# A change to a kernel

A Trainium2 kernel in raw Bass. Each change is traced through the code before it is run; then its result is given, and at the end why.

## The inputs

The reference program's inputs, by name, type and shape:

~~~text
x: float32 [3125, 256]
src: int32 [53125]
dst: int32 [53125]
L0_gnn_w: float32 [1]
L0_gnn_W1: float32 [64, 256]
L0_gnn_W2: float32 [32, 64]
L0_gnn_W3: float32 [256, 32]
L0_mix_Wq: float32 [256, 256]
L0_mix_Wkv: float32 [512, 256]
L0_mix_Wproj: float32 [256, 256]
L0_mix_bproj: float32 [256]
L0_ffn_router_w: float32 [8, 256]
L0_ffn_w1: float32 [8, 256, 256]
L0_ffn_b1: float32 [8, 256]
L0_ffn_w2: float32 [8, 256, 256]
L0_ffn_b2: float32 [8, 256]
~~~

## The kernel

This version passes the check below. Parts that the changes do not touch are left out, as marked.

~~~python
from contextlib import ExitStack
import concourse.bass as bass
import concourse.mybir as mybir
from concourse.alu_op_type import AluOpType as ALU
F32, F16, BF16 = mybir.dt.float32, mybir.dt.float16, mybir.dt.bfloat16
F32R = mybir.dt.float32r
I32, U32 = mybir.dt.int32, mybir.dt.uint32
ACT = mybir.ActivationFunctionType
AX_X = mybir.AxisListType.X
N, D = 3125, 256
NE = 53125
TP = 125
NT = N // TP
J = 5
G = NT // J
EC = NE // TP
P = 128
H1, H2 = 64, 32
NX = 8
HD = 32
NH = D // HD
EPS = 1e-5
MAGIC = 12582912.0
# ... lines 24 to 30 stand in the diff
GT = TP // W
CODE = 16384
KW = 126
BLOCKS = [(0, 4), (4, 8), (8, 12), (12, 16), (16, 20), (20, 24), (24, 25)]
NBLK = len(BLOCKS)
HALF_TILES = 12
MC = 31
ROUT = [(0, 2), (2, 7), (7, 12), (12, 17), (17, 22), (22, 25)]
NR = len(ROUT)
BEHIND = 3
# ... lines 41 to 51 stand in the diff
    codes = nc.dram_tensor("codes", (NE, 1), F32, kind="Internal").ap()
    xs = nc.dram_tensor("xs", (RR + (P - TP) * NT, ROW), F32, kind="Internal").ap()
    xs_next = nc.dram_tensor("xs_next", (RR, WIDE), F32, kind="Internal").ap()
    with ExitStack() as ctx:
        def sb(name, shape, dt=F32):
            return ctx.enter_context(nc.sbuf_tensor(name, shape, dt))
        def sem(name):
            return ctx.enter_context(nc.semaphore(name))
        bank = [ctx.enter_context(nc.psum_tensor(f"bank{i}", [P, 512], F32)) for i in range(8)]
        agg = bank[0:3]
        lg_ps = bank[3]
        m0, m1, h0, h1 = bank[4:8]
        y0, y1, spare = bank[0:3]
        spread_ps, mix_ps = h0, h1
# ... lines 66 to 72 stand in the diff
            def __init__(self, name, words):
                self.t, self.at, self.words = sb(name, [P, words]), 0, words
            def restart(self, at=0):
                self.at = at
                return self
            def take(self, rows, n, dt=F32):
                words = n if dt in (F32, I32) else (n + 1) // 2
                v = self.t[0:rows, self.at:self.at + words]
                self.at += words
                assert self.at <= self.words
                return v if dt == F32 else v.bitcast(dt)[:, 0:n]
        rows = sb("rows", [P, NT, ROW])
        xb = rows[0:TP, :, 0:D]
# ... lines 86 to 105 left out
        assert r.at <= adjT_at + NT * P
# ... lines 107 to 109 left out
        assert r.at <= adjT_at - 2
# ... lines 111 to 114 left out
        x2 = r.take(TP, 3 * J * D).rearrange("p (s j d) -> p s j d", s=3, j=J)
# ... lines 116 to 118 left out
        to_row = r.take(P, NCH, I32)
        past = r.take(1, 2 * MC * NX).rearrange("p (r c x) -> p r c x", r=2, c=MC)
        passed_by = r.take(1, MC * NX).rearrange("p (c x) -> p c x", c=MC)
# ... lines 122 to 127 stand in the diff
        spill_t = r.take(TP, NT + 1, BF16)[:, 0:NT]
        spill_dst = r.take(TP, 1, I32)
        spill_rhs = r.take(TP, N + 1, BF16)[:, 0:N]
# ... lines 131 to 167 left out
        ones = sb("ones", [TP, P])
# ... lines 169 to 171 left out
        iota_x = sb("iota_x", [TP, J, NX])
# ... lines 173 to 175 left out
        epsc = sb("epsc", [TP, 1])
        warm = sb("warm", [TP, 1])
        ones16 = sb("ones16", [P, P], BF16)
        before = sb("before", [TP, TP], BF16)
        token_of = sb("token_of", [TP, NT])
        base = sb("base", [TP, 2 * NX])
        null = sb("null", [P, WIDE])
# ... lines 183 to 189 left out
        list_row = sb("list_row", [1, 2, NX + 1])
# ... lines 191 to 210 left out
        ksum = sb("ksum", [P, 2])
        ksum_of = sb("ksum_of", [P, 2, NH])
        den = sb("den", [TP, 2, 2 * NH])
# ... lines 214 to 236 stand in the diff
        ends = sb("ends", [1, 2, NX])
        expert_i = sb("expert_i", [1, 2 * MC], I32)
        row_of = sb("row_of", [1, 2 * MC], I32)
        need_of = sb("need_of", [1, MC], I32)
        edges_in, z_in, gnn_in, q_in, kv_in, mix_in, ffn_in = map(sem, (
            "edges_in", "z_in", "gnn_in", "q_in", "kv_in", "mix_in", "ffn_in"))
        x_in = [sem(f"x_in{g}") for g in range(G)]
        pool_set, pool_step, iotas_set, eps_set, dve_step, act_step = map(sem, (
            "pool_set", "pool_step", "iotas_set", "eps_set", "dve_step", "act_step"))
        stats_done, std_done, shift_done, xn_done, xn_added, bp_added = map(sem, (
            "stats_done", "std_done", "shift_done", "xn_done", "xn_added", "bp_added"))
        t1_ready, t1_copied, zk_ready, z_copied, q_read, q_ready, k_read = map(sem, (
            "t1_ready", "t1_copied", "zk_ready", "z_copied", "q_read", "q_ready", "k_read"))
        k_done, qp_done, ctx_used, ctx_ready, ctx_copied, ksum_done, ctx_turned, ctx_back = map(sem, (
            "k_done", "qp_done", "ctx_used", "ctx_ready", "ctx_copied", "ksum_done", "ctx_turned", "ctx_back"))
        heads_ready, heads_masked, mout_ready, mout_done = map(sem, (
            "heads_ready", "heads_masked", "mout_ready", "mout_done"))
        zstep, zparts_done, ztab_stored = map(sem, ("zstep", "zparts_done", "ztab_stored"))
        codes_done, codes_stored, diag_done, first_ready, row_done, rows_landed, start_done = map(sem, (
            "codes_done", "codes_stored", "diag_done", "first_ready", "row_done", "rows_landed", "start_done"))
        wins_landed = [sem(f"wins_landed{b}") for b in range(NB)]
        rows_in = [sem(f"rows_in{b}") for b in range(NB)]
        value_done, held_done, held_ready, turned, keys_done, spill_known = map(sem, (
            "value_done", "held_done", "held_ready", "turned", "keys_done", "spill_known"))
        pad_zeroed, wident_done, koh_done, loh_done, chunk_ready, adj_done = map(sem, (
            "pad_zeroed", "wident_done", "koh_done", "loh_done", "chunk_ready", "adj_done"))
        turned_in = [sem(f"turned_in{s}") for s in range(2)]
        summed, agg_ready = map(sem, ("summed", "agg_ready"))
        den_ready, den_inv, widened, den_spread, qn_done, mix_ready, mix_added = map(sem, (
            "den_ready", "den_inv", "widened", "den_spread", "qn_done", "mix_ready", "mix_added"))
        spill_copied, spill_landed, spill_step, spill_ready, spill_summed = map(sem, (
            "spill_copied", "spill_landed", "spill_step", "spill_ready", "spill_summed"))
        h1_done, h1_dve, g2_ready, h2_act, h2_dve = map(sem, ("h1_done", "h1_dve", "g2_ready", "h2_act", "h2_dve"))
        w_in, b2_in, b2_step, b2_done, rows_set, null_set, nulls_stored = map(sem, (
            "w_in", "b2_in", "b2_step", "b2_done", "rows_set", "null_set", "nulls_stored"))
        g3_ready, x2_done, stats2_done, var2_done, std2_done, shift2_done, tk_done = map(sem, (
            "g3_ready", "x2_done", "stats2_done", "var2_done", "std2_done", "shift2_done", "tk_done"))
        t3_ready, tkT_done, lg_ready, lg_read, diff_done, ex_done, oh_done, pos_ready, pos_read = map(sem, (
# ... lines 275 to 280 stand in the diff
        xt_ready, xT_done, w_copied, hid_ready, gelu_done, y_ready, ys_done = map(sem, (
            "xt_ready", "xT_done", "w_copied", "hid_ready", "gelu_done", "y_ready", "ys_done"))
        passed, restored, below_done = sem("passed"), sem("restored"), sem("below_done")
# ... lines 284 to 288 left out
        def quad_of(tile):
            g = [lo <= tile < hi for lo, hi in ROUT].index(True)
            j = tile - ROUT[g][0]
            return slice(j % 3 * H2, (j % 3 + 1) * H2), max(2 * g - 1, 0) + j // 3
        def copies_to(g):
            return sum(3 if hi - lo == J else 2 for lo, hi in ROUT[:g])
        def h2_at(lo, hi, step=1):
            return h2T.rearrange("p (s n) -> p s n", n=TP)[:, lo:hi:step, :]
        def ps_at(ps, lo, hi, step=1):
            return ps[:, 0:4 * TP].rearrange("p (s n) -> p s n", n=TP)[:, lo:hi:step, :]
# ... lines 299 to 307 left out
        def _(sp):
            def load_x(g):
                tiles = a["x"].rearrange("(g t p) d -> g p t d", p=TP, g=G)[g]
                sp.dma_start(xb[0:112, g * J:(g + 1) * J, :], tiles[0:112]).then_inc(x_in[g], 16)
                sp.dma_start(xb[112:TP, g * J:(g + 1) * J, :], tiles[112:TP]).then_inc(x_in[g], 16)
            for g in range(3):
                load_x(g)
            sp.dma_start(src, a["src"].rearrange("(p c) -> p c", p=TP)).then_inc(edges_in, 16)
            sp.dma_start(dst[:], a["dst"].rearrange("(p c) -> p c", p=TP)).then_inc(edges_in, 16)
            for g in range(3, G):
                load_x(g)
            sp.dma_start(wself[:], a["w"].rearrange("(a b) -> a b", a=1).to_broadcast([TP, 1])).then_inc(gnn_in, 16)
            sp.dma_start(w2g[0:H1, :], a["W2T"]).then_inc(gnn_in, 16)
            sp.dma_start(w2g[H1:2 * H1, :], a["W2T"]).then_inc(gnn_in, 16)
            for q in range(3):
                sp.dma_start(w3g[q * H2:(q + 1) * H2, :], a["W3T"]).then_inc(gnn_in, 16)
            sp.dma_start(b2own[:], a["b2"].rearrange("e (q f) -> (e q) f", f=NX * D // P)).then_inc(b2_in, 16)
            sp.dma_start(bp[:], a["bp"].rearrange("(a d) -> a d", a=1).to_broadcast([TP, D])).then_inc(mix_in, 16)
            sp.dma_start(wp[:], a["WpT"].rearrange("(k p) h -> p k h", p=P)).then_inc(mix_in, 16)
            sp.wait_ge(codes_done, 1)
            sp.dma_start(codes.rearrange("(p c) a -> p (c a)", p=TP), code).then_inc(codes_stored, 16)
            sp.dma_start(rw[:], a["rT"].rearrange("(k p) h -> p k h", p=P)).then_inc(ffn_in, 16)
            sp.wait_ge(null_set, 1)
            sp.dma_start(rows[TP:P, :, :], null[0:P - TP, 0:ROW].rearrange("p (a d) -> p a d", a=1).to_broadcast(
                [P - TP, NT, ROW])).then_inc(spare_rows, 16)
            for to, w in ((xs, ROW), (xs_next, WIDE)):
                sp.dma_start(to[NX * CAP:RR, :].rearrange("(b p) d -> p b d", p=P),
                             null[:, 0:w].rearrange("p (a d) -> p a d", a=1).to_broadcast([P, NULLS, w])
                             ).then_inc(nulls_stored, 16)
            sp.wait_ge(keys_done, 2)
            sp.wait_ge(codes_stored, 16)
            for k in range(2):
                for at, name in ((k * D, "w1"), ((2 + k) * D, "w2")):
                    sp.dma_start(w_all[:, :, at:at + D], a[name].rearrange("e (k p) f -> k p e f", p=P)[k]
                                 ).then_inc(w_in, 16)
            sp.dma_start(w_all[:, :, 4 * D:WROW], a["b1T"].rearrange("p (e k) -> p e k", e=NX)).then_inc(w_in, 16)
            sp.wait_ge(b2_step, 5)
            sp.wait_ge(rows_set, 3)
            for s in range(3):
                sp.dma_start(b2all[s:s + 1, :, :].rearrange("a e d -> a (e d)"), b2part[:, s, :]).then_inc(b2_done, 16)
            sp.wait_ge(xn_done, NT)
            sp.wait_ge(ctx_used, NT)
            for t in range(NT):
                sp.wait_ge(adj_done, NBLK * (t + 1))
                if t >= 2:
                    sp.wait_ge(summed, t - 1)
                sp.dma_start_transpose(adjT[:, t % 2, :, :], adj[:, t % 2, :, :]).then_inc(turned_in[t % 2], 16)
# ... lines 355 to 361 stand in the diff
                    sp.wait_ge(added[c % XB], c // XB * 16)
                if c < MC:
                    sp.dma_start(xch[:, c % XB, 0:ROW], xs[bass.ds(at, P), :]).then_inc(xch_in[c % XB], 16)
                else:
                    sp.wait_ge(landed, sp.value_load(need_of[0:1, c - MC:c - MC + 1], min_val=1, max_val=MC))
                    sp.dma_start(xch[:, c % XB, :], xs_next[bass.ds(at, P), :]).then_inc(xch_in[c % XB], 16)
            sp.wait_ge(table_done, 1)
            sp.wait_ge(nulls_stored, (2 + 2 * NX) * 16)
            sp.wait_ge(sent, NT * 16)
            for c in range(NCH):
                load_chunk(c)
            for s in range(XB):
                sp.wait_ge(added[s], len(range(s, NCH, XB)) * 16)
        @block.gpsimd
        def _(pool):
            nc.gpsimd.memset(epsc[:], EPS).then_inc(eps_set, 1)
# ... lines 378 to 384 left out
            nc.gpsimd.memset(before[:], 1.0).then_inc(rows_set, 1)
            nc.gpsimd.memset(null[:, 0:D], 0.0)
            nc.gpsimd.memset(null[:, ROW:WIDE], 0.0)
            nc.gpsimd.memset(null[:, D:ROW], NOWHERE).then_inc(null_set, 1)
            nc.gpsimd.memset(b2all[:], 0.0).then_inc(rows_set, 1)
            nc.gpsimd.memset(rows[0:TP, :, D:ROW], 0.0).then_inc(rows_set, 1)
            pool.wait_ge(pool_step, 2)
            nc.gpsimd.affine_select(out=ident[:], in_=ident[:], compare_op=ALU.not_equal, fill=1.0, base=0,
                                    pattern=[[-1, P]], channel_multiplier=1).then_inc(pool_set, 1)
# ... lines 394 to 397 left out
            nc.gpsimd.iota(iota16[:], [[1, P]], base=0, channel_multiplier=0,
                           allow_small_or_imprecise_dtypes=True)
            nc.gpsimd.iota(iota_x[:], [[0, J], [1, NX]], base=0, channel_multiplier=0,
                           allow_small_or_imprecise_dtypes=True).then_inc(iotas_set, 1)
            blocks = same_head[:].rearrange("p (b c) -> p b c", c=HD)
            nc.gpsimd.affine_select(out=blocks, in_=blocks, compare_op=ALU.is_ge, fill=0.0, base=0,
                                    pattern=[[-HD, P // HD], [0, HD]], channel_multiplier=1).then_inc(pool_step, 1)
            pool.wait_ge(pool_step, 3)
            nc.gpsimd.affine_select(out=blocks, in_=blocks, compare_op=ALU.is_ge, fill=0.0, base=HD - 1,
                                    pattern=[[HD, P // HD], [0, HD]], channel_multiplier=-1)
# ... lines 408 to 410 left out
            def set_tables():
                pool.wait_ge(rows_set, 3)
                nc.gpsimd.affine_select(out=before[:], in_=before[:], compare_op=ALU.is_gt, fill=0.0, base=0,
                                        pattern=[[1, TP]], channel_multiplier=-1)
# ... lines 415 to 421 stand in the diff
                nc.gpsimd.iota(chunk_of[:], [[1, MC]], base=0, channel_multiplier=0,
                               allow_small_or_imprecise_dtypes=True)
                nc.gpsimd.iota(list_row[:, :, NX], [[0, 2]], base=NX * CAP + NULLS * P - MC * P, channel_multiplier=0,
                               allow_small_or_imprecise_dtypes=True)
                nc.gpsimd.iota(chunk_row[:], [[P, MC]], base=0, channel_multiplier=0,
                               allow_small_or_imprecise_dtypes=True).then_inc(rows_set, 1)
                pool.wait_ge(rows_set, 4)
                nc.gpsimd.tensor_copy(rows[0:TP, :, D], token_of[:]).then_inc(rows_set, 1)
            def keep(t):
                pool.wait_ge(xn_done, t + 1)
                nc.gpsimd.tensor_scalar(xb[:, t, :], xb[:, t, :], rstd1[:, t:t + 1], shift[:, t:t + 1], ALU.mult,
                                        ALU.add).then_inc(xn_added, 1)
            def split_z(g):
# ... lines 435 to 438 left out
                nc.gpsimd.tensor_tensor(zr[:], z[:, here, :], zparts[:, here, 0, :], ALU.subtract).then_inc(zstep, 1)
# ... lines 440 to 442 left out
                nc.gpsimd.tensor_tensor(zparts[:, here, 2, :], zr[:], zparts[:, here, 1, :],
                                        ALU.subtract).then_inc(zparts_done, 1)
# ... lines 445 to 474 left out
            for t in range(NT):
# ... lines 476 to 479 left out
                nc.gpsimd.tensor_copy(wide[:, t % 2, :].rearrange("p (h a) -> p h a", a=HD),
                                      heads.to_broadcast([TP, NH, HD])).then_inc(widened, 1)
# ... lines 482 to 484 left out
                nc.gpsimd.tensor_tensor(xb[:, t, :], xb[:, t, :], bp[:], ALU.add).then_inc(bp_added, 1)
# ... lines 486 to 505 left out
            def send(t):
                nc.gpsimd.indirect_dma_start(xs, bass.IndirectOffsetOnAxis(slot_i[:, t, 0:1], 0),
                                             rows[:, t, :], None).then_inc(sent, 16)
# ... lines 509 to 514 stand in the diff
            def hand_on(c):
                pool.wait_ge(ys_done, c + 1)
                nc.gpsimd.indirect_dma_start(xs_next, bass.IndirectOffsetOnAxis(to_row[:, c:c + 1], 0),
                                             xch[:, c % XB, :], None, bounds_check=RR - 1, oob_is_err=False
                                             ).then_inc(added[c % XB], 16)
            def write_rows(c):
                pool.wait_ge(ys_done, c + 1)
                nc.gpsimd.indirect_dma_start(out, bass.IndirectOffsetOnAxis(to_row[:, c:c + 1], 0),
                                             xch[:, c % XB, PART:WIDE], None, bounds_check=N - 1, oob_is_err=False
# ... lines 524 to 536 left out
        def _(act):
# ... lines 538 to 543 left out
            nc.scalar.activation(std[:, 0:J], mv[:, 0:J, 1], ACT.Sqrt, bias=epsc[:]).then_inc(std_done, 1)
# ... lines 545 to 550 left out
            def read_projections(t):
                s = t % 2
                act.wait_ge(zk_ready, t + 1)
                nc.scalar.copy(z[:, t, :], (y0, y1)[s][0:TP, 0:H1]).then_inc(z_copied, 1)
# ... lines 555 to 557 left out
                nc.scalar.activation(rk[:, s, :], (y0, y1)[s][0:TP, H1:H1 + D], ACT.Relu).then_inc(k_read, 1)
# ... lines 559 to 563 left out
            def store_chunks(n):
# ... lines 565 to 572 left out
                to = adj[:, t % 2, :, 0:TP].rearrange("p t (c u) -> p c t u", u=W)[:, lo:hi, :, :]
# ... lines 574 to 576 left out
            for t in range(NT):
                if t in (1, 8):
                    lo, hi = (J, 3 * J) if t == 1 else (3 * J, NT)
                    act.wait_ge(stats_done, 2 if t == 1 else 3)
                    nc.scalar.activation(std[:, lo:hi], mv[:, lo:hi, 1], ACT.Sqrt, bias=epsc[:]).then_inc(std_done, 1)
# ... lines 582 to 596 left out
            nc.scalar.activation(h2_at(0, 3)[0:64], ps_at(m0, 0, 3)[0:64], ACT.Relu)
            nc.scalar.activation(h2_at(1, 2)[64:96], ps_at(m0, 1, 2)[64:96], ACT.Relu).then_inc(h2_act, 1)
            act.wait_ge(g2_ready, 3)
# ... lines 600 to 609 stand in the diff
                for j in range(hi - lo):
                    nc.scalar.activation(xb[:, lo + j, :], x2[:, g % 3, j, :], ACT.Identity,
                                         scale=rstd2[:, g % 2, j:j + 1], bias=shift2[:, g % 2, j:j + 1]).then_inc(tk_done, 1)
            def copy_tokens(g):
                n = ROUT[g][1] - ROUT[g][0]
# ... lines 615 to 618 left out
                for k, ps in enumerate((m0, m1)):
                    nc.scalar.copy(tkT[:, g % 2, k, 0:wide], ps[:, 0:wide]).then_inc(tkT_done, 1)
                if n == J:
                    nc.scalar.copy(tkT[:, g % 2, :, 4 * TP:5 * TP], h0[:, 0:CB].rearrange("p (k n) -> p k n", k=2)
                                   ).then_inc(tkT_done, 1)
# ... lines 624 to 627 left out
            for g in range(NR):
# ... lines 629 to 631 left out
                act.wait_ge(diff_done, g + 1)
# ... lines 633 to 651 left out
            def restore(c):
                s = c % XB
                nc.scalar.activation(xch[:, s, PART:WIDE], xch[:, s, 0:D], ACT.Identity,
                                     scale=xch[:, s, SPAN:SPAN + 1], bias=xch[:, s, MEAN:MEAN + 1]).then_inc(restored, 1)
# ... lines 656 to 665 left out
        def _(dve):
# ... lines 667 to 680 left out
            def shifts(t0, t1, n):
# ... lines 682 to 684 left out
                nc.vector.scalar_tensor_tensor(shift[:, t0:t1], mv[:, t0:t1, 0], -1.0, rstd[:, t0:t1], ALU.mult,
                                               ALU.mult).then_inc(shift_done, 1)
                dve.wait_ge(shift_done, n)
            def normalize(t):
                if t >= 4:
                    dve.wait_ge(ctx_used, t - 3)
                nc.vector.tensor_scalar(xn[:, t % 4, 0:D], xb[:, t, :], rstd[:, t:t + 1], shift[:, t:t + 1],
                                        ALU.mult, ALU.add).then_inc(xn_done, 1)
# ... lines 693 to 712 left out
            def finish_codes():
# ... lines 714 to 716 left out
                nc.vector.tensor_scalar(diag, ident[0:TP, 0:TP], gid[:, 0:1], None, ALU.mult).then_inc(diag_done, 1)
            def find_rows():
# ... lines 719 to 721 left out
                first = setup_ps[0:TP, 0:TP].rearrange("p (a n) -> p a n", a=1).to_broadcast([TP, NB, TP])
# ... lines 723 to 738 left out
            def read_windows(second):
                if not second:
                    for b in range(NB):
                        dve.wait_ge(wins_landed[b], 16)
                    nc.vector.tensor_tensor(
                        value, win, group_code[:].rearrange("p (b a) -> p b a", a=1).to_broadcast([TP, NB, P]),
                        ALU.subtract).then_inc(value_done, 1)
                else:
                    dve.wait_ge(value_done, 1)
                    flat = "p b n -> p (b n)"
# ... lines 749 to 753 left out
            def make_keys(second):
# ... lines 755 to 762 left out
                got = setup_ps[:, 0:n]
# ... lines 764 to 872 left out
            def divide(t):
# ... lines 874 to 876 left out
                nc.vector.tensor_tensor(qn[:, t % 2, :], spread_ps[:, 0:CB], qp_all[:, t, :],
                                        ALU.mult).then_inc(qn_done, 1)
# ... lines 879 to 892 left out
            with dve.If(dve.value_load(spill[0:1, 0:1], min_val=0, max_val=1) > 0):
                dve.wait_ge(summed, NT)
                with dve.Fori(0, EC) as c:
# ... lines 896 to 901 left out
                    nc.vector.tensor_tensor(
                        spill_rhs.rearrange("p (t l) -> p t l", t=NT),
                        spill_l.rearrange("p (a l) -> p a l", a=1).to_broadcast([TP, NT, TP]),
                        spill_t.rearrange("p (t a) -> p t a", a=1).to_broadcast([TP, NT, TP]), ALU.mult
                    ).then_inc(spill_ready, 1)
                dve.wait_ge(spill_summed, EC)
            def relu(to, got):
                return nc.vector.tensor_scalar(to, got, 0.0, None, ALU.max)
            dve.wait_ge(agg_ready, 1)
            relu(h1T[:, 2 * 4 * TP:3 * 4 * TP], agg[2][:, 0:4 * TP])
            relu(h1T[0:H1, 3 * 4 * TP:3 * 4 * TP + TP], lg_ps[0:H1, 0:TP]).then_inc(h1_dve, 1)
# ... lines 913 to 919 left out
            def chain(ins):
                link(ins)
            def add_graph(g):
# ... lines 923 to 940 stand in the diff
                n = hi - lo
# ... lines 942 to 954 stand in the diff
                dve.wait_ge(lg_read, g + 1)
                for j in range(n):
# ... lines 957 to 974 stand in the diff
                return per_token[:, 0:n].rearrange("p (n a) -> p n a", a=1).to_broadcast([TP, n, 2])
            def weigh(g):
                lo, hi = ROUT[g]
                n = hi - lo
                dve.wait_ge(ex_done, g + 1)
                nc.vector.tensor_tensor(first[:, 0:n, :], first[:, 0:n, :], of_both(ex, n), ALU.max)
                chain(nc.vector.tensor_scalar(exs[:, 0:n], ex[:, 0:n], 1.0, None, ALU.add))
# ... lines 982 to 1004 stand in the diff
            for g in range(NR):
                if g + 1 < NR:
                    scale(g + 1)
                choose(g)
                if g + 2 < NR:
                    add_graph(g + 2)
                weigh(g)
# ... lines 1012 to 1020 stand in the diff
                last = nc.vector.tensor_tensor(upto[:, r2, :, :], up_to[:], nch[:, r2:r2 + 1, :].to_broadcast([1, NX, NX]),
                                               ALU.mult)
            chain(last)
            chain(nc.vector.tensor_reduce(ends[:], upto[:], AX_X, ALU.add))
            for r2 in range(2):
                last = nc.vector.tensor_tensor(past[:, r2, :, :], ends[:, r2:r2 + 1, :].to_broadcast([1, MC, NX]),
                                               chunk_of[:].rearrange("p (c a) -> p c a", a=1).to_broadcast([1, MC, NX]),
                                               ALU.is_le)
            chain(last)
            nc.vector.tensor_tensor(passed_by, past[:, 1, :, :], ends[:, 0:1, :].to_broadcast([1, MC, NX]), ALU.mult)
            chain(nc.vector.tensor_reduce(expert_f[:], past[:], AX_X, ALU.add))
            chain(nc.vector.tensor_reduce(need[:], passed_by, AX_X, ALU.max))
            nc.vector.tensor_scalar(need_of[:], need[:], 1.0, None, ALU.max)
            chain(nc.vector.scalar_tensor_tensor(list_row[:, :, 0:NX], ends[:], -float(P), list_row[:, :, 0:NX],
                                                 ALU.mult, ALU.add))
            chain(nc.vector.tensor_tensor(to_next[:], list_row[:, :, 1:NX + 1], list_row[:, :, 0:NX], ALU.subtract))
            for r2 in range(2):
# ... lines 1038 to 1058 left out
            def weigh_rows(c):
# ... lines 1060 to 1065 left out
                nc.vector.scalar_tensor_tensor(xch[:, s, PART:WIDE], y_ps[c % 2][:, 0:D], xch[:, s, weight:weight + 1],
                                               xch[:, s, PART:WIDE], ALU.mult, ALU.add).then_inc(ys_done, 1)
# ... lines 1068 to 1075 left out
        def _(pe):
# ... lines 1077 to 1080 left out
            def keep_clock(ps, n):
                for _ in range(n):
                    nc.tensor.matmul(ps[:], ones16[:], zeros[:], start=True, stop=True)
# ... lines 1084 to 1171 left out
            def add_up(t, i):
# ... lines 1173 to 1183 left out
                if i == 3:
                    first, end = rows_of(t)
                    to = agg[(t % HALF_TILES) // 4][first:end, (t % 4) * TP:(t % 4 + 1) * TP] if t < NT - 1 else \
# ... lines 1187 to 1267 left out
            zero(lg_ps[:, 0:TP], False).then_inc(agg_ready, 1)
# ... lines 1269 to 1271 left out
            def graph2(ps, tiles, first):
                for t in tiles:
                    half, end = rows_of(t)
                    q, at = quad_of(t)
                    to = 2 if t == NT - 1 else at - first
# ... lines 1277 to 1286 left out
            def graph3(g):
                lo, hi = ROUT[g]
                pe.wait_ge(h2_act, 1 if g < 3 else 2)
                if g >= 2:
                    pe.wait_ge(h2_dve, 1 if g < NR - 1 else 2)
                if g >= 1:
                    pe.wait_ge(x2_done, lo)
                for t in range(lo, hi):
                    q, at = quad_of(t)
                    nc.tensor.matmul(by_token[t - lo], h2T[q, at * TP:(at + 1) * TP], w3g[q, :],
                                     start=True, stop=True).then_inc(g3_ready, 1)
            def transpose_tokens(g):
# ... lines 1299 to 1302 left out
                else:
                    pe.wait_ge(tkT_done, copies_to(g))
                pe.wait_ge(tk_done, hi)
                for j in range(hi - lo):
                    for k in range(2):
                        ps = (m0, m1)[k][:, j * TP:(j + 1) * TP] if j < 4 else h0[:, k * TP:(k + 1) * TP]
                        last = nc.tensor.transpose(ps, xb[:, lo + j, k * P:(k + 1) * P], ident[0:TP, 0:TP])
                last.then_inc(t3_ready, 1)
            def logits(g):
                pe.wait_ge(tkT_done, copies_to(g + 1))
# ... lines 1313 to 1316 left out
                for j in range(ROUT[g][1] - ROUT[g][0]):
                    for k in range(2):
                        last = nc.tensor.matmul(lg_ps[0:TP, j * NX:(j + 1) * NX], tkT[:, g % 2, k, j * TP:(j + 1) * TP],
# ... lines 1320 to 1339 stand in the diff
            graph3(1)
            keep_clock(lg_ps, 7)
            transpose_tokens(0)
            keep_clock(lg_ps, 4)
            logits(0)
            for g in range(NR):
                if g + 2 < NR:
                    graph3(g + 2)
                if g + 1 < NR:
                    pe.wait_ge(tkT_done, copies_to(g + 1))
                    keep_clock(m0, 8)
                    transpose_tokens(g + 1)
                positions(g)
                if g + 1 < NR:
                    pe.wait_ge(lg_read, g + 1)
                    keep_clock(lg_ps, 3)
# ... lines 1356 to 1364 stand in the diff
                if c >= 2:
                    pe.wait_ge(xT_done, c - 1)
                for k in range(2):
# ... lines 1368 to 1381 left out
            def second_layer(c):
                pe.wait_ge(gelu_done, c + 1)
                if c >= 2:
                    pe.wait_ge(ys_done, c - 1)
                nc.tensor.matmul(y_ps[c % 2][:, 0:D], ones16[:], b2c[:, c % 3, :], start=True, stop=False)
                for f in range(2):
# ... lines 1388 to 1398 stand in the diff
            for c in range(NCH):
                if c + 2 < NCH:
                    turn_rows(c + 2)
# ... lines 1402 to 1425 left out
~~~

## The check

Each version is built for the chip and then run in the instruction-level simulator with its race detector on. The run must end, and the outputs must be finite and agree with the reference within bounds. A version can fail by a data race, a semaphore race, a deadlock, NaN or inf, wrong values, a read of memory that it has not written, or a refusal by the build. The simulator fills memory that was never written with NaN and refuses most reads of bytes that still belong to an earlier tile. The race detector takes semaphore waits and drains, with what follows from them, as order. Queue order serves between TensorE's matmuls and transposes, except in the row-tile case below; on another engine it does not order a compute instruction's write after an earlier compute instruction's read, whatever the distance. It also counts as data races, when nothing orders them, two engines on one PSUM bank and 32-partition quadrant, reads included; two matmuls from different row tiles of one tiling mode into one bank and quadrant; and two Pool instructions in which different Q7 cores both read or both write the same 16 partitions, the cores being counted from each operand's start partition. A wait on an engine's compute instruction covers its earlier compute instructions. Most reads of SBUF or PSUM bytes last written under another tensor's name are refused, padding included.

## Change 1, to the kernel above

~~~diff
--- before.py
+++ after.py
@@ -24,7 +24,7 @@
 CB = 2 * TP
 ROW = D + 6
 PART, WIDE = ROW, ROW + D
-TOKEN, NEXT, W_LOW, W_HIGH, SPAN, MEAN = range(D, D + 6)
+TOKEN, NEXT, W_LOW, W_HIGH, MEAN, SPAN = range(D, D + 6)
 W = 5
 NG = N // W
 NB = NG // TP
@@ -41,11 +41,13 @@
 EARLY_COUNTS = {21: (0,), 22: (1, 2), 23: (3, 4), 24: (5, 6)}
 XB = 8
 NCH = 2 * MC
-CAP = P + N + 3
+CAP = 27 * TP
+FRONT = 2 * TP
 NULLS = MC - -(-N // P)
 RR = NX * CAP + NULLS * P
 NOWHERE = 65536.0
 CTX0 = 128
+assert CAP >= FRONT + N and FRONT >= P and CAP % TP == 0
 assert NG == NB * TP and GT * W == TP and NE % TP == 0
 def build(nc, a, out):
     ztab = nc.dram_tensor("ztab", (N, 3 * H1), BF16, kind="Internal").ap()
@@ -66,7 +68,7 @@
         ctx_ps = (lg_ps[:, CTX0:CTX0 + D + 1], spare[:, 0:D + 1])
         setup_ps = m1
         den_ps = h0[0:TP, CB:CB + NH]
-        by_token = [y0[0:TP, 0:D], y1[0:TP, 0:D], spare[0:TP, 0:D], y0[0:TP, D:2 * D], y1[0:TP, D:2 * D]]
+        by_token = [ps[0:TP, h * D:(h + 1) * D] for ps in (y0, y1, spare) for h in range(2)]
         pos_ps = h1
         xt_ps, hid_ps, y_ps = (y0, y1), (m0, m1), (h0, h1)
         class Region:
@@ -122,6 +124,7 @@
         expert_f, prior, first_row = (r.take(1, 2 * MC).rearrange("p (r c) -> p r c", r=2) for _ in range(3))
         need = r.take(1, MC)
         upto = r.take(1, 2 * NX * NX).rearrange("p (r x y) -> p r x y", r=2, x=NX)
+        oh = r.take(TP, NT * 2 * NX, BF16).rearrange("p (t r x) -> p t r x", t=NT, r=2)
         r.restart()
         spill_rows = r.take(TP, 3 * H1, BF16).rearrange("p (s h) -> p s h", s=3)
         spill_l = r.take(TP, TP, BF16)
@@ -214,23 +217,19 @@
         wide = sb("wide", [TP, 2, D])
         qn = sb("qn", [P, 2, 2 * TP])
         stats2 = sb("stats2", [TP, 2, J, 6])
-        mv2 = sb("mv2", [TP, 2, J, 2])
         std2 = sb("std2", [TP, 2, J])
         rstd2 = sb("rstd2", [TP, 2, J])
         shift2 = sb("shift2", [TP, 2, J])
         lg = sb("lg", [TP, J, NX])
         top = sb("top", [TP, J, NX])
         top_at = sb("top_at", [TP, J, NX], U32)
-        top_atf = sb("top_atf", [TP, J, 2])
         role = sb("role", [TP, J, 2])
         first = sb("first", [TP, J, 2])
         ex = sb("ex", [TP, J])
         exs = sb("exs", [TP, J])
-        oh = sb("oh", [TP, J, 2, NX], BF16)
-        ohs = sb("ohs", [TP, 2, NX])
         cum = sb("cum", [TP, 2 * NX], BF16)
         place = sb("place", [TP, J, 2 * NX])
-        slot_f = sb("slot_f", [TP, J, 2])
+        slot_f = sb("slot_f", [TP, J])
         slot_i = sb("slot_i", [P, NT, 1], I32)
         held_of = sb("held_of", [1, 2, NX])
         nch = sb("nch", [1, 2, NX])
@@ -275,6 +274,7 @@
             "t3_ready", "tkT_done", "lg_ready", "lg_read", "diff_done", "ex_done", "oh_done", "pos_ready", "pos_read"))
         slot_done, cum_done, cnt_ready, table_done = map(sem, (
             "slot_done", "cum_done", "cnt_ready", "table_done"))
+        span_done, top_done, slot_known = sem("span_done"), sem("top_done"), sem("slot_known")
         sent, landed, spare_rows = sem("sent"), sem("landed"), sem("spare_rows")
         xch_in = [sem(f"xch_in{s}") for s in range(XB)]
         added = [sem(f"added{s}") for s in range(XB)]
@@ -355,7 +355,7 @@
                 if 2 <= t < 2 + 2 * NX:
                     r2, e = divmod(t - 2, NX)
                     to, w = ((xs, ROW), (xs_next, WIDE))[r2]
-                    sp.dma_start(to[e * CAP:e * CAP + P, :], null[:, 0:w]).then_inc(nulls_stored, 16)
+                    sp.dma_start(to[e * CAP + FRONT - P:e * CAP + FRONT, :], null[:, 0:w]).then_inc(nulls_stored, 16)
             def load_chunk(c):
                 at = sp.value_load(row_of[0:1, c:c + 1], min_val=0, max_val=RR - P)
                 if c >= XB:
@@ -415,7 +415,7 @@
                 nc.gpsimd.iota(token_of[:], [[TP, NT]], base=0, channel_multiplier=1,
                                allow_small_or_imprecise_dtypes=True).then_inc(rows_set, 1)
                 nc.gpsimd.iota(slot_i[:, :, 0], [[P - TP, NT]], base=RR - TP, channel_multiplier=1)
-                nc.gpsimd.iota(base[:], [[0, 2], [CAP, NX]], base=P, channel_multiplier=0,
+                nc.gpsimd.iota(base[:], [[0, 2], [CAP, NX]], base=FRONT, channel_multiplier=0,
                                allow_small_or_imprecise_dtypes=True)
                 nc.gpsimd.iota(e_diff[:], [[1, NX], [-1, NX]], base=0, channel_multiplier=0,
                                allow_small_or_imprecise_dtypes=True)
@@ -509,6 +509,7 @@
             pool.wait_ge(spare_rows, 16)
             for g, (lo, hi) in enumerate(ROUT):
                 pool.wait_ge(tk_done, hi)
+                pool.wait_ge(span_done, g + 1)
                 pool.wait_ge(slot_done, g + 1)
                 for t in range(lo, hi):
                     send(t)
@@ -600,10 +601,15 @@
             nc.scalar.activation(h2_at(5, 9)[0:64], ps_at(h0, 0, 4)[0:64], ACT.Relu)
             nc.scalar.activation(h2_at(5, 9, 2)[64:96], ps_at(h0, 0, 4, 2)[64:96], ACT.Relu).then_inc(h2_act, 1)
             def token_scale(g):
-                n = ROUT[g][1] - ROUT[g][0]
+                lo, hi = ROUT[g]
                 act.wait_ge(var2_done, g + 1)
-                nc.scalar.activation(std2[:, g % 2, 0:n], mv2[:, g % 2, 0:n, 1], ACT.Sqrt, bias=epsc[:]
+                if g >= 2:
+                    act.wait_ge(shift2_done, g - 1)
+                nc.scalar.activation(std2[:, g % 2, 0:hi - lo], rows[0:TP, lo:hi, SPAN], ACT.Sqrt, bias=epsc[:]
                                      ).then_inc(std2_done, 1)
+                act.wait_ge(std2_done, g + 1)
+                nc.scalar.activation(rows[0:TP, lo:hi, SPAN], std2[:, g % 2, 0:hi - lo], ACT.Identity,
+                                     bias=ones[:, 0:1]).then_inc(span_done, 1)
             def normalize_tokens(g):
                 lo, hi = ROUT[g]
                 act.wait_ge(shift2_done, g + 1)
@@ -923,18 +929,18 @@
                 lo, hi = ROUT[g]
                 if g >= 3:
                     dve.wait_ge(tk_done, ROUT[g - 3][1])
-                dve.wait_ge(g3_ready, hi)
-                for t in range(lo, hi):
-                    nc.vector.scalar_tensor_tensor(x2[:, g % 3, t - lo, :], by_token[t - lo], 0.0, xb[:, t, :],
-                                                   ALU.max, ALU.add).then_inc(x2_done, 1)
+                for t in range(lo, hi, 2):
+                    end = min(t + 2, hi)
+                    dve.wait_ge(g3_ready, end)
+                    got = (y0, y1, spare)[(t - lo) // 2][0:TP, 0:(end - t) * D].rearrange("p (j d) -> p j d", d=D)
+                    nc.vector.scalar_tensor_tensor(x2[:, g % 3, t - lo:end - lo, :], got, 0.0, xb[:, t:end, :],
+                                                   ALU.max, ALU.add).then_inc(x2_done, end - t)
                 for t in range(lo, hi):
                     dve.wait_ge(x2_done, t + 1)
                     nc.vector.bn_stats(stats2[:, g % 2, t - lo, :], x2[:, g % 3, t - lo, :]).then_inc(stats2_done, 1)
                 dve.wait_ge(stats2_done, hi)
-                if g >= 2:
-                    dve.wait_ge(std2_done, g - 1)
                 for j in range(hi - lo):
-                    last = nc.vector.bn_aggr(mv2[:, g % 2, j, :], stats2[:, g % 2, j, :])
+                    last = nc.vector.bn_aggr(rows[0:TP, lo + j, MEAN:SPAN + 1], stats2[:, g % 2, j, :])
                 last.then_inc(var2_done, 1)
             def scale(g):
                 lo, hi = ROUT[g]
@@ -942,13 +948,12 @@
                 dve.wait_ge(std2_done, g + 1)
                 if g >= 2:
                     dve.wait_ge(tk_done, ROUT[g - 2][1])
-                nc.vector.tensor_scalar(rows[0:TP, lo:hi, SPAN], std2[:, g % 2, 0:n], 1.0, None, ALU.add)
-                nc.vector.tensor_copy(rows[0:TP, lo:hi, MEAN], mv2[:, g % 2, 0:n, 0])
                 chain(nc.vector.reciprocal(rstd2[:, g % 2, 0:n], std2[:, g % 2, 0:n]))
-                nc.vector.scalar_tensor_tensor(shift2[:, g % 2, 0:n], mv2[:, g % 2, 0:n, 0], -1.0, rstd2[:, g % 2, 0:n],
+                nc.vector.scalar_tensor_tensor(shift2[:, g % 2, 0:n], rows[0:TP, lo:hi, MEAN], -1.0, rstd2[:, g % 2, 0:n],
                                                ALU.mult, ALU.mult).then_inc(shift2_done, 1)
             def choose(g):
-                n = ROUT[g][1] - ROUT[g][0]
+                lo, hi = ROUT[g]
+                n = hi - lo
                 dve.wait_ge(lg_ready, g + 1)
                 nc.vector.tensor_copy(lg[:, 0:n, :].rearrange("p j x -> p (j x)"), lg_ps[0:TP, 0:n * NX]
                                       ).then_inc(lg_read, 1)
@@ -957,18 +962,16 @@
                     last = nc.vector.max(top[:, j, :], lg[:, j, :])
                 chain(last)
                 for j in range(n):
-                    nc.vector.max_index(top_at[:, j, :], top[:, j, :], lg[:, j, :])
+                    last = nc.vector.max_index(top_at[:, j, :], top[:, j, :], lg[:, j, :])
+                last.then_inc(top_done, 1)
                 nc.vector.tensor_tensor(ex[:, 0:n], top[:, 0:n, 1], top[:, 0:n, 0], ALU.subtract).then_inc(diff_done, 1)
-                dve.wait_ge(diff_done, g + 1)
-                chain(nc.vector.tensor_copy(top_atf[:, 0:n, :], top_at[:, 0:n, 0:2]))
+                dve.wait_ge(top_done, g + 1)
                 for r2, (order, pick) in enumerate(((ALU.is_lt, ALU.min), (ALU.is_gt, ALU.max))):
-                    nc.vector.tensor_tensor(first[:, 0:n, r2], top_atf[:, 0:n, 0], top_atf[:, 0:n, 1], order)
-                    last = nc.vector.tensor_tensor(role[:, 0:n, r2], top_atf[:, 0:n, 0], top_atf[:, 0:n, 1], pick)
+                    nc.vector.tensor_tensor(first[:, 0:n, r2], top_at[:, 0:n, 0], top_at[:, 0:n, 1], order)
+                    last = nc.vector.tensor_tensor(role[:, 0:n, r2], top_at[:, 0:n, 0], top_at[:, 0:n, 1], pick)
                 chain(last)
-                if g >= 1:
-                    dve.wait_ge(pos_ready, g)
                 for r2 in range(2):
-                    last = nc.vector.tensor_tensor(oh[:, 0:n, r2, :], iota_x[:, 0:n, :],
+                    last = nc.vector.tensor_tensor(oh[:, lo:hi, r2, :], iota_x[:, 0:n, :],
                                                    role[:, 0:n, r2:r2 + 1].to_broadcast([TP, n, NX]), ALU.is_equal)
                 last.then_inc(oh_done, 1)
             def of_both(per_token, n):
@@ -982,23 +985,15 @@
                 chain(nc.vector.reciprocal(exs[:, 0:n], exs[:, 0:n]))
                 nc.vector.tensor_tensor(rows[0:TP, lo:hi, W_LOW:W_HIGH + 1], first[:, 0:n, :], of_both(exs, n), ALU.mult)
                 dve.wait_ge(pos_ready, g + 1)
-                flat = base[:].rearrange("p (a n) -> p a n", a=1).to_broadcast([TP, n, 2 * NX])
                 nc.vector.tensor_tensor(place[:, 0:n, :], pos_ps[0:TP, 0:n * 2 * NX].rearrange("p (j n) -> p j n", j=n),
-                                        flat, ALU.add).then_inc(pos_read, 1)
+                                        oh[:, lo:hi].rearrange("p j r x -> p j (r x)"), ALU.mult).then_inc(pos_read, 1)
                 dve.wait_ge(pos_read, g + 1)
-                chain(nc.vector.tensor_tensor(place[:, 0:n, :], place[:, 0:n, :],
-                                              oh[:, 0:n].rearrange("p j r x -> p j (r x)"), ALU.mult))
-                chain(nc.vector.tensor_reduce(slot_f[:, 0:n, :], place[:, 0:n, :].rearrange("p j (r x) -> p j r x", r=2),
-                                              AX_X, ALU.add))
-                nc.vector.tensor_copy(rows[0:TP, lo:hi, NEXT], slot_f[:, 0:n, 1])
-                nc.vector.tensor_copy(slot_i[0:TP, lo:hi, :], slot_f[:, 0:n, 0:1]).then_inc(slot_done, 1)
-                if g + 1 < NR:
-                    chain(nc.vector.tensor_reduce(ohs[:], oh[:, 0:n].rearrange("p j r x -> p r x j"), AX_X, ALU.add))
-                    nc.vector.tensor_tensor(cum[:], cum[:], ohs[:].rearrange("p r x -> p (r x)"), ALU.add
-                                            ).then_inc(cum_done, 1)
-            nc.vector.memset(cum[:], 0.0).then_inc(cum_done, 1)
-            dve.wait_ge(cum_done, 1)
+                nc.vector.tensor_reduce(slot_f[:, 0:n], place[:, 0:n, 0:NX], AX_X, ALU.add).then_inc(slot_known, 1)
+                nc.vector.tensor_reduce(rows[0:TP, lo:hi, NEXT], place[:, 0:n, NX:2 * NX], AX_X, ALU.add)
+                dve.wait_ge(slot_known, g + 1)
+                nc.vector.tensor_copy(slot_i[0:TP, lo:hi, 0], slot_f[:, 0:n]).then_inc(slot_done, 1)
             dve.wait_ge(rows_set, 6)
+            nc.vector.tensor_scalar(cum[:], base[:], 1.0 / TP, None, ALU.mult).then_inc(cum_done, 1)
             add_graph(0)
             scale(0)
             add_graph(1)
@@ -1012,9 +1007,9 @@
             nc.vector.tensor_scalar(up_to[:], e_diff[:], 0.0, None, ALU.is_ge)
             dve.wait_ge(cnt_ready, 1)
             counts = lg_ps[0:1, 0:2 * NX].rearrange("p (r x) -> p r x", r=2)
-            chain(nc.vector.tensor_copy(held_of[:], counts))
-            nc.vector.tensor_tensor(list_row[:, :, 0:NX], held_of[:], base[0:1, :].rearrange("p (r x) -> p r x", r=2),
-                                    ALU.add)
+            nc.vector.tensor_copy(list_row[:, :, 0:NX], counts)
+            chain(nc.vector.tensor_tensor(held_of[:], counts, base[0:1, :].rearrange("p (r x) -> p r x", r=2),
+                                          ALU.subtract))
             chain(nc.vector.tensor_scalar(nch[:], held_of[:], 1.0 / P, (P - 1.0) / P - 0.5 + 0.25 / P, ALU.mult, ALU.add))
             chain(nc.vector.tensor_scalar(nch[:], nch[:], MAGIC, -MAGIC, ALU.add, ALU.add))
             for r2 in range(2):
@@ -1320,20 +1315,25 @@
                                                 rw[:, k, :], start=(k == 0), stop=(k == 1))
                 last.then_inc(lg_ready, 1)
             def positions(g):
-                rows_n = ROUT[g][1] - ROUT[g][0]
-                pe.wait_ge(oh_done, g + 1)
-                pe.wait_ge(cum_done, g + 1)
+                lo, hi = ROUT[g]
+                rows_n = hi - lo
+                n = 2 * NX
+                placed = pos_ps[0:TP, 0:rows_n * n]
                 if g >= 1:
                     pe.wait_ge(pos_read, g)
-                n = 2 * NX
-                nc.tensor.matmul(pos_ps[0:TP, 0:rows_n * n], before[:], oh[:, 0:rows_n].rearrange("p j r x -> p (j r x)"),
+                else:
+                    pe.wait_ge(cum_done, 1)
+                nc.tensor.matmul(placed.rearrange("p (j n) -> p j n", n=n), ones16[0:TP, 0:TP],
+                                 cum[:].rearrange("p (a n) -> p a n", a=1).to_broadcast([TP, rows_n, n]),
                                  start=True, stop=False)
-                for j in range(rows_n - 1):
-                    later = oh[:, j, :, :].rearrange("p (a r) x -> p a (r x)", a=1).to_broadcast([TP, rows_n - 1 - j, n])
-                    nc.tensor.matmul(pos_ps[0:TP, (j + 1) * n:rows_n * n].rearrange("p (j n) -> p j n", n=n),
+                for t in range(hi - 1):
+                    if t == lo:
+                        pe.wait_ge(oh_done, g + 1)
+                    j = max(t + 1 - lo, 0)
+                    later = oh[:, t, :, :].rearrange("p (a r) x -> p a (r x)", a=1).to_broadcast([TP, rows_n - j, n])
+                    nc.tensor.matmul(placed[:, j * n:].rearrange("p (j n) -> p j n", n=n),
                                      ones16[0:TP, 0:TP], later, start=False, stop=False)
-                nc.tensor.matmul(pos_ps[0:TP, 0:rows_n * n].rearrange("p (j n) -> p j n", n=n), ones16[0:TP, 0:TP],
-                                 cum[:].rearrange("p (a n) -> p a n", a=1).to_broadcast([TP, rows_n, n]),
+                nc.tensor.matmul(placed, before[:], oh[:, lo:hi].rearrange("p j r x -> p (j r x)"),
                                  start=False, stop=True).then_inc(pos_ready, 1)
             graph3(0)
             keep_clock(lg_ps, 7)
@@ -1356,9 +1356,9 @@
                     logits(g + 1)
             pe.wait_ge(lg_read, NR)
             nc.tensor.matmul(lg_ps[0:1, 0:2 * NX], ones16[0:TP, 0:1], cum[:], start=True, stop=False)
-            for j in range(ROUT[-1][1] - ROUT[-1][0]):
-                last = nc.tensor.matmul(lg_ps[0:1, 0:2 * NX], ones16[0:TP, 0:1], oh[:, j, :, :].rearrange("p r x -> p (r x)"),
-                                        start=False, stop=(j == ROUT[-1][1] - ROUT[-1][0] - 1))
+            for t in range(NT):
+                last = nc.tensor.matmul(lg_ps[0:1, 0:2 * NX], ones16[0:TP, 0:1], oh[:, t, :, :].rearrange("p r x -> p (r x)"),
+                                        start=False, stop=(t == NT - 1))
             last.then_inc(cnt_ready, 1)
             def turn_rows(c):
                 pe.wait_ge(xch_in[c % XB], (c // XB + 1) * 16)
@@ -1388,11 +1388,12 @@
                     last = nc.tensor.matmul(y_ps[c % 2][:, 0:D], hT[:, c % 2, f * P:(f + 1) * P],
                                             wc[:, c % 3, (2 + f) * D:(3 + f) * D], start=False, stop=(f == 1))
                 last.then_inc(y_ready, 1)
+            pe.wait_ge(tkT_done, copies_to(NR))
+            keep_clock(m0, 22)
             pe.wait_ge(pos_read, NR)
             pe.wait_ge(x2_done, NT)
-            pe.wait_ge(tkT_done, copies_to(NR))
             pe.wait_ge(table_done, 1)
-            keep_clock(m0, 20)
+            keep_clock(m0, 8)
             turn_rows(0)
             turn_rows(1)
             first_layer(0)
~~~

### Trace

1. Hunks in order.
 - `TOKEN, ... MEAN, SPAN`: two columns of `rows` swap.
 - `CAP = 27 * TP`, `FRONT = 2 * TP`: the DRAM slot geometry and `RR` change.
 - `by_token`: tokens 0 to 5 go to banks y0, y0, y1, y1, spare, spare.
 - `oh` moves into a Region view with all 25 tiles; `mv2`, `top_atf` and `ohs` go; `slot_f` shrinks.
 - Semaphores `span_done`, `top_done`, `slot_known` are added.
 - The SP null stores move to `FRONT - P`; `base` starts at FRONT.
 - Pool waits on `span_done` before it sends.
 - ACT `token_scale` reads the variance from `rows`, then writes std + 1 back.
 - DVE `add_graph` handles pairs of tiles; `scale`, `choose`, `weigh` and the final counts are rewritten.
 - PE `positions` is reordered, the count matmuls run over NT, and the `keep_clock` waits move.

2. Geometry. CAP = 3375 and FRONT + N = 250 + 3125 = 3375, so the assert holds with equality. RR = 8·3375 + 6·128 = 27768. The nulls for list e fill e·3375 + 122 to e·3375 + 250, just before the first slot at e·3375 + 250. The last list ends at 27000, where the shared null rows begin. `list_row[:, :, NX]` is 27768 - 3968 = 23800, and chunk 25 then lies at 27000. This agrees.

3. Does `cum` in BF16 lose the base? `cum = base * (1.0 / TP)` gives 2 + 27e, from 2 to 191. BF16 holds integers up to 256, and the tiny error of 1/125 rounds away. The ones matmul over 125 rows returns 125·(2 + 27e) = 250 + 3375e. The fp32 sums are exact. `rows_set` 6 covers the earlier Pool iota of `base`. The values stand.

4. `positions`. For g = 0 (lo 0, hi 2): the cum matmul has start=True; t = 0 has j = 1 and adds to tile 1; then `before` with stop=True. For g = 1 (lo 2, hi 7): t = 0 and 1 have j = 0 and t = 2 has j = 1, up to t = 5 with j = 4. For the last g (22 to 25): t up to 23. Each tile gets all earlier ones. The `oh_done` wait falls at t == lo, before any read of this group's `oh`; earlier groups were waited for earlier. Bank h1 is rewritten after `pos_read` g. Every operand starts at partition 0 with 125 rows, so these matmuls do not change row tile.

5. `token_scale`. `bn_aggr` writes mean and variance to `MEAN:SPAN+1`, two adjacent columns in the right order after the swap. ACT reads SPAN, waits `std2_done` g+1, then overwrites SPAN, so its own read is ordered. ACT's Identity also reads `std2[:, g % 2]`, and ACT rewrites that two groups later with no direct wait on `span_done`. Is that write ordered? `var2_done` g+1 comes from `add_graph(g)`, which DVE runs after `choose(g-2)`. That waited for `lg_ready`, whose PE logits waited for `tkT_done` of group g-2, issued by ACT after the normalisation of that group. The normalisation needs `shift2_done` and follows the Identity if the left-out call order is the natural one. On that reading the chain closes it. DVE's own reciprocal read is covered by `shift2_done` g-1. The first writer of `ones` is in left-out lines.

6. DVE `choose` and `weigh`. `top_done` orders the `max_index` results before the comparisons, which now read U32 directly; the Trainium skill says integer operands are converted by VectorE, exact below 2^24. `place` is masked by `oh` as it leaves PSUM, with one PSUM input. `slot_known` orders `slot_f` before its copy. The second reduction has no increment of its own, but `slot_done` on the later copy covers it for Pool's send. `oh` is never rewritten, so the removed `pos_ready` wait in `choose` is not needed. Fits.

7. `add_graph` against `by_token`. At g = 0 DVE waits `g3_ready` 2 and reads y0 columns 0 to 512, one bank of 512 fp32. At g = 1, t = 2 waits for 4 and reads y0, t = 4 waits for 6 and reads y1, and t = 6 waits for 7 and reads spare columns 0 to 256. While DVE reads one bank, PE may write only the next, and `graph3(g)` for g >= 1 waits `x2_done` lo. PE and DVE therefore do not meet on a bank.

8. Do the PE writes in one bank meet each other? `graph3` does `nc.tensor.matmul(by_token[t - lo], h2T[q, at * TP:(at + 1) * TP], w3g[q, :], start=True, stop=True)`, with `q` from `quad_of`: `slice(j % 3 * H2, (j % 3 + 1) * H2)`, H2 = 32. So token j contracts over 32 partitions starting at 0, 32 or 64: row tile j % 3.
 - Old layout: token 0 y0, 1 y1, 2 spare, 3 y0, 4 y1. The row tiles are 0, 1, 2, 0, 1, so every bank saw only one row tile.
 - New layout at g = 0: token 0 is row tile 0 into y0 columns 0 to 256; token 1 is row tile 1 into y0 columns 256 to 512. Both outputs cover partitions 0 to 124, hence the same four quadrants.
 - At g = 1: y0 gets row tiles 0 and 1; y1 gets row tiles 2 and 0; spare gets row tile 1 alone.

9. Does a line order the two? The loop `for t in range(lo, hi):` holds no wait between its matmuls; the waits on `h2_act`, `h2_dve` and `x2_done` all stand before it. `then_inc(g3_ready, 1)` is only awaited by DVE. Queue order does not serve across row tiles, and disjoint columns do not help: the Trainium skill's PSUM page says two TensorE writes from different row tiles of one tiling mode into one bank and quadrant raise the collision and that software must synchronise them. Nothing closes this, in any group.

10. Remaining places. The count matmuls all accumulate in `lg_ps` from partition 0 after `lg_read` NR. `counts` now includes base and `held_of` subtracts it, while `list_row` takes the raw counts; both agree with the former meaning. `keep_clock(m0, 22)` follows the `tkT_done` wait for ACT's last read of m0. The `oh` view takes 200 words of `r`; the region bounds are left out, and `take` asserts on overflow.

11. Weighing. Geometry, exactness, `positions` and the scalar handshakes hold on the printed lines. The repacked `by_token` puts tokens 0 and 1, from row tiles 0 and 1, into y0 with no order, already at `graph3(0)` and on every schedule. The forecast is a data race reported on bank y0 between the first two `graph3` matmuls.

Verdict before the run: it fails with a data race (chance of passing: 4 in 100).

### Result

The version failed with a data race.

~~~text
PsumBankConflict: PSUM bank conflict (core 0): PE WRITE(bank0) and the earlier PE WRITE(bank0) both use PSUM bank 0, partitions 0-31, and nothing orders them: the earlier instruction is PE instruction #1632 and engine PE is only synchronized with PE instructions through #1613. PSUM collision: two Tensor Engine matmuls from different row tiles (stationary operands at SBUF partitions 0 and 32, tiling mode 32x128) write the same PSUM bank quadrant (partitions 0-124 and 0-124) without ordering. The PE array runs different row tiles of one tiling mode concurrently; on trn2 this is NRT error 1004 (PSUM_COLLISION) at 4 or more fp32 columns per matmul and silently wrong sums at 1-2 columns.
Prior Instruction I-8618 :  PE Matmult wait:S[h2_act]>=1 out=[dt.float32@bank0_set:[[512, 125], [1, 256]]] in=[dt.float32@w3g_set:[[256, 32], [1, 256]], dt.float32@region_z_set:[[4000, 32], [1, 125]]] start_tensor_calc=True stop_tensor_calc=True tile_size=(32, 128) tile_position=(0, 0)  update:S[g3_ready]++1
Current Instruction I-8619 :  PE Matmult out=[dt.float32@bank0_set+256:[[512, 125], [1, 256]]] in=[dt.float32@w3g_set+8192:[[256, 32], [1, 256]], dt.float32@region_z_set+128000:[[4000, 32], [1, 125]]] start_tensor_calc=True stop_tensor_calc=True tile_size=(32, 128) tile_position=(32, 0)  update:S[g3_ready]++1
~~~

## Trying a fix

Steps 8 and 9 found this fault. I-8618 is token 0's `graph3` matmul, tile_position (0, 0), into bank0 (y0) columns 0 to 255. I-8619 is token 1's, tile_position (32, 0), at bank0+256; PE is synchronized only through #1613. A completion wait must separate the writes in every packed bank.

~~~diff
--- before.py
+++ after.py
@@ -1289,4 +1289,6 @@
                 for t in range(lo, hi):
                     q, at = quad_of(t)
+                    if t > lo:
+                        pe.wait_ge(g3_ready, t)
                     nc.tensor.matmul(by_token[t - lo], h2T[q, at * TP:(at + 1) * TP], w3g[q, :],
                                      start=True, stop=True).then_inc(g3_ready, 1)
~~~

After matmul t - 1, `g3_ready` stands at t, so the new wait cannot deadlock and orders tokens 0 and 1, and 2 and 3, of every group. The DVE pair reads keep their banks and order. What may still fail was hidden by this early stop: the `oh` region, the `std2` reuse, and the left-out order of ACT's calls. Those look sound on the printed lines. Chance of passing: 77 in 100.

The patched version passed the check.

The run confirms that PE's own wait removes the reported conflict and hides no second fault in the check; it was not run on a chip.

It cures the fault but adds more order than the banks need: waits before the third and fifth matmul of a group separate different banks. No run tested them apart. All overlap between a group's matmuls is given up.

"orders tokens 0 and 1, and 2 and 3, of every group" is wrong: the first group has two tokens, the last three. "look sound on the printed lines" guesses at left-out lines for the `oh` region and ACT's call order.

## Why change 1 failed

The rule, in the check and in the Trainium skill's PSUM page alike, is that PE queue order does not serve across row tiles of one tiling mode in one bank and quadrant, and disjoint columns do not help. Before the change no wait protected these matmuls: within a group the old `by_token` gave each bank a single row tile, so queue order was enough.

The fault is real on a chip: the skill page and the message give error 1004 at 4 or more columns, and these matmuls have 256.

The trace in hindsight. The forecast was right. Steps 8 and 9 decided it.

One step is false. Step 7 says "While DVE reads one bank, PE may write only the next". But at g = 1 DVE waits `g3_ready` 4 and reads y0, holding tiles 2 and 3, while PE may go on with tiles 4, 5 and 6, so it may already be two banks on, in spare. The conclusion that they do not meet still holds, also in the patched version, where PE's new waits are on its own matmuls and not on DVE.

Step 5 rests on left-out call order, as it says; the patched version keeps that handshake, so the simulator did not object there.

To carry over. When matmul outputs are repacked into shared PSUM banks, list each one's stationary start partition beside its bank: two different row tiles of one tiling mode in one bank and quadrant need a wait or an explicit drain between them, even at disjoint columns.
